# A change to a kernel

A Trainium2 kernel in raw Bass. Each change is traced through the code before it is run; then its result is given, and at the end why.

## The inputs

From the reference program:

~~~python
kernel_name = 'mk_cond_seq_d2_seqx_r4_2eda0f'
~~~

The reference program's inputs, by name, type and shape:

~~~text
x: float32 [128, 64, 256]
itok_B_0_2: int32 [128]
itok_B_0_15: int32 [128]
L0_cond_w1_nr: float32 [256, 256]
L0_cond_b1_nr: float32 [256]
L0_cond_w2_nr: float32 [256, 256]
L0_cond_b2_nr: float32 [256]
L0_cond_w1_tsr: float32 [256, 256]
L0_cond_b1_tsr: float32 [256]
L0_cond_w2_tsr: float32 [256, 256]
L0_cond_b2_tsr: float32 [256]
L0_cond_w1_sr: float32 [256, 512]
L0_cond_b1_sr: float32 [512]
L0_cond_w2_sr: float32 [512, 256]
L0_cond_b2_sr: float32 [256]
L0_cond_w3_sr: float32 [256, 256]
L0_cond_b3_sr: float32 [256]
L0_cond_gamma: float32 [256]
L0_cond_beta: float32 [256]
L1_cond_down_W: float32 [64, 256]
L1_cond_down_b: float32 [64]
L1_cond_up_W: float32 [256, 64]
L1_cond_up_b: float32 [256]
L1_cond_expert_W: float32 [16, 64, 64]
L1_cond_expert_b: float32 [16, 64]
L1_cond_domain_emb: float32 [16, 64]
L1_cond_ln_gamma: float32 [256]
L1_cond_ln_beta: float32 [256]
~~~

## The kernel

This version passes the check below.

~~~python
from contextlib import ExitStack
import concourse.bass as bass
from concourse import mybir
ALU = mybir.AluOpType
ACT = mybir.ActivationFunctionType
F32 = mybir.dt.float32
F32R = mybir.dt.float32r
I32 = mybir.dt.int32
U32 = mybir.dt.uint32
ET = mybir.EngineType
NB = 128
TOK = 64
D = 256
A = 64
E = 16
NV = E + 2
G = 4
NG = 35
NGMIN = 32
NS = NG * G
EPS = 1e-5
XB = 21
C_LTRI = 0
C_IOTA = 128
C_IOTA4 = C_IOTA + NS
C_ADD8 = C_IOTA4 + 4
C_B = C_ADD8 + 8
C_B2 = C_B + 1
C_ROWS = C_B2 + 1
C_END = C_ROWS + NS
V_B1 = 0
V_B2 = 8
V_B2SR = 14
V_G1 = 16
V_BE1 = 18
V_DB = 20
V_END = 21
W1OFF = {0: (0, 256), 1: (512, 256), 2: (1024, 512)}
SR = 2
LATE = 31
W1SEQ = (2, 0, 1)
PE_ORDER = [('L1', -1), ('XP0', -2), ('XP1', -2), ('HP1', -2), ('HP0', -2), ('L2', -1), ('EX0', -4), ('HT', -3), ('EX1', -4),
            ('T', 1)]
ACT_ORDER = [('Gf', -1), ('AB0', -2), ('AB1', -2), ('Th', 1), ('Gsr', 0), ('G2', -3), ('F', -5), ('TH', -2)]
DVE_ORDER = [('C0', -1), ('E1', -1), ('C1', -1), ('Hf', 0), ('BM0', -3), ('X21', -3), ('B2', -4), ('Tl', 2), ('D2', -4),
             ('Hsr', 1), ('Zl', -2), ('BM1', -3), ('BN1', 0), ('BN0', 0), ('AM', -3), ('AG', 0), ('X20', -2),
             ('E2', -3)]
POOL_ORDER = [('O', -4), ('R2', -2), ('R1', 1), ('S', 1)]
def routed_experts_kernel(nc, x, cd, cst, ident, vec, w1, w2t, w2, dn, we, upx, be, rows, out):
    with ExitStack() as ctx:
        def sb(name, shape, dt):
            return ctx.enter_context(nc.sbuf_tensor("sb_" + name, shape, dt))
        def sem(name):
            return ctx.enter_context(nc.semaphore(name))
        psT, psH0, psH1, psY0, psY1, psZ, psU0, psU1 = [
            ctx.enter_context(nc.psum_tensor("ps_" + n, [128, 512], F32))
            for n in ("T", "H0", "H1", "Y0", "Y1", "Z", "U0", "U1")]
        psH = (psH0, psH1)
        psY = (psY0, psY1)
        psU = (psU0, psU1)
        cds = sb("cd", [NB, 2], I32)
        csts = sb("cst", [128, C_END], F32)
        idn = sb("idn", [128, 128], F32)
        ones = sb("ones", [128, 128], F32)
        msk = sb("msk", [128, 8], I32)
        clsf = sb("clsf", [128, 1], F32)
        ohlt = sb("ohlt", [128, 8], F32)
        ai = sb("ai", [128, 8], I32)
        am = sb("am", [128, 8], I32)
        posj = sb("posj", [128, 8], F32)
        pos = sb("pos", [128, 1], F32)
        Vm = sb("Vm", [128, 5], F32)
        Msel = sb("Msel", [128, NS], F32)
        ri = sb("ri", [5, NS], I32)
        gi = sb("gi", [5, 36], I32)
        vecs = sb("vec", [128, V_END], F32)
        w1h = sb("w1h", [128, 2048], F32R)
        w1l = sb("w1l", [128, 2048], F32R)
        wt = sb("wt", [128, 4, 2, 2, D + A], F32R)
        l2h = sb("l2h", [128, 4, D], F32R)
        l2l = sb("l2l", [128, 4, D], F32R)
        b1t = sb("b1t", [128, 5, 4], F32)
        b2t = sb("b2t", [128, 4, 2], F32)
        dns = sb("dn", [128, 2, 2 * A], F32)
        g1 = sb("g1", [128, 2, A], F32)
        gc = sb("gc", [128, 2, A], F32)
        xtab = sb("xtab", [128, 2, D], F32R)
        cb = sb("cb", [128, 1], F32)
        upxs = sb("upx", [A + 2, D], F32)
        bes = sb("be", [A, 2 * E], F32)
        bcol = sb("bcol", [A + 2, NV], F32)
        ch = sb("ch", [NV, D], F32R)
        cl = sb("cl", [NV, D], F32R)
        utab = sb("utab", [128, NV, 2, D], F32R)
        rws = sb("rows", [128, 3, D], F32)
        nhalf = sb("nhalf", [128, 2], F32)
        tmp = sb("tmp", [128, 2], F32)
        xb = sb("xb", [128, XB, 2, D], F32)
        w1r = xb[:, 4:8, :, :].rearrange("p a b c -> p (a b c)")
        w2r = xb[:, 8:13, :, :].rearrange("p a b c -> p (a b) c")
        w2ts = xb[:, 13:16, :, :]
        wes = xb[0:A, 16:21, :, :].rearrange("p a b c -> p (a b c)")[:, 0:NV * 2 * A].rearrange(
            "p (a b) -> p a b", a=NV)
        xh = sb("xh", [128, 3, 2, D], F32R)
        xl = sb("xl", [128, 3, 2, D], F32R)
        hh = sb("hh", [128, 2, 2, D], F32R)
        hl = sb("hl", [128, 2, 2, D], F32R)
        h1h = sb("h1h", [128, 4, D], F32R)
        h1l = sb("h1l", [128, 4, D], F32R)
        st1 = sb("st1", [128, 2, 2, 6], F32)
        mv1 = sb("mv1", [128, 2, 2, 2], F32)
        ve1 = sb("ve1", [128, 2, 2], F32)
        rs1 = sb("rs1", [128, 3, 2], F32)
        t1 = sb("t1", [128, 3, 2, D], F32)
        ab = sb("ab", [128, 2, 2, 2 * A], F32)
        ss = sb("ss", [128, 2, 2, A], F32)
        th = sb("th", [128, 2, 2, 2, A], F32)
        p2 = sb("p2", [128, 2, 2, 3, A], F32R)
        p1 = sb("p1", [128, 2, 2, 3, A], F32R)
        x2 = sb("x2", [128, 2, 2, D], F32)
        st2 = sb("st2", [128, 2, 2, 6], F32)
        mv2 = sb("mv2", [128, 2, 2, 2], F32)
        ve2 = sb("ve2", [128, 2, 2], F32)
        rs2 = sb("rs2", [128, 2, 2], F32)
        nb2 = sb("nb2", [128, 2, 2], F32)
        zf = sb("zf", [128, 2, 2, D], F32)
        of = sb("of", [128, 2, 2, D], F32)
        s_cd, s_cst, s_idn, s_vec, s_dn, s_we, s_up, s_be, s_rw, s_w2t, s_w2, s_l2, s_c = [
            sem("ld_" + n) for n in "cd cst idn vec dn we up be rw w2t w2 l2 c".split()]
        s_w1 = [sem(f"ld_w1_{k}") for k in range(3)]
        s_x = [sem(f"ld_x{k}") for k in range(XB)]
        s_o = [sem(f"st_o{k}") for k in range(2)]
        done = {n: sem("d_" + n) for n in (
            "msk clsf ohlt vcol var rank ai am pos msel rows route ones nhalf zero "
            "b1p b2t g1 gm gc cb b1t w2g w1h0 w1h1 w1h2 w1l0 w1l1 w1l2 wth wtl xtab xlo w2gh w2gl "
            "l2h l2l bcol cps chi clo crow").split()}
        uP, uA, uV = [sem("u" + n) for n in "PAV"]
        pT, pL, pX, pZ, aT, aS, aG, aH, aZ, aF, vT, vS, vH, vE, vZ, vF, vB, qS, qR, qM, qO, q2 = [
            sem(n) for n in "pT pL pX pZ aT aS aG aH aZ aF vT vS vH vE vZ vF vB qS qR qM qO q2".split()]
        pY, pU, aB, vN, vA, vC, vX, vM, vW, vD, vO = [
            [sem(f"{n}{t}") for t in range(2)] for n in "pY pU aB vN vA vC vX vM vW vD vO".split()]
        block = ctx.enter_context(nc.Block())
        reason = "computed on the chip from comparisons, always in range"
        class Regs:
            def __init__(self, eng, et):
                self.eng, self.et, self.quads, self.flags, self.routed = eng, et, {}, {}, False
            def load(self, ap, lo, hi):
                if not self.routed:
                    self.routed = True
                    self.eng.wait_ge(done["route"], 1)
                _, v = nc.values_load_multi_w_load_instructions(
                    ap, engines=[self.et], min_val=lo, max_val=hi,
                    skip_runtime_bounds_check_because=reason)
                return v
            def cls(self, g):
                q = g // 4
                if q not in self.quads:
                    self.quads.pop(q - 3, None)
                    self.quads[q] = self.load(gi[2:3, 4 * q:4 * q + 4], 0, 3)
                return self.quads[q][g % 4]
            def live(self, g):
                if not self.flags:
                    v = self.load(gi[4:5, NGMIN:NGMIN + 4], 0, 1)
                    for k in range(NG - NGMIN):
                        self.flags[NGMIN + k] = v[k]
                return self.flags[g]
        def run(eng, regs, g, fn):
            if g < 0 or g >= NG:
                return
            regs.cls(g)
            if g >= NGMIN:
                with eng.If(regs.live(g) != 0):
                    fn(g)
            else:
                fn(g)
        def steps(eng, regs, order, stages, after):
            lags = [lag for _, lag in order]
            for it in range(-max(lags), NG - min(lags)):
                for name, lag in order:
                    g = it + lag
                    run(eng, regs, g, stages[name])
                    for fn in after.get((name, g), ()):
                        fn()
        def both(stages, **fns):
            for name, fn in fns.items():
                for t in range(2):
                    stages[f"{name}{t}"] = lambda g, fn=fn, t=t: fn(g, t)
            return stages
        @block.sync
        def _(sp):
            regs = Regs(sp, ET.SP)
            sp.dma_start(cds[:], cd[:]).then_inc(s_cd, 16)
            sp.dma_start(csts[:], cst[:]).then_inc(s_cst, 16)
            for k in W1SEQ:
                o, n = W1OFF[k]
                sp.dma_start(w1r[:, o:o + 2 * n], w1[:, o:o + 2 * n]).then_inc(s_w1[k], 16)
            def load(g):
                if g >= XB:
                    sp.wait_ge(pT, g - XB + 1)
                elif g == 4:
                    sp.wait_ge(done["b1p"], 1)
                    for k in range(3):
                        sp.wait_ge(done[f"w1l{k}"], 1)
                elif g == 8:
                    sp.wait_ge(done["wtl"], 1)
                    sp.wait_ge(done["l2l"], 1)
                elif g == 13:
                    sp.wait_ge(done["w2g"], 1)
                elif g == 16:
                    sp.wait_ge(uP, NV // 2)
                v = regs.load(ri[0:1, 4 * g:4 * g + 4], 0, NB - 1)
                for j in range(G):
                    sp.dma_start(xb[TOK * (j % 2):TOK * (j % 2) + TOK, g % XB, j // 2, :],
                                 x[bass.ds(v[j], 1), :, :].rearrange("a t d -> (a t) d")).then_inc(s_x[g % XB], 16)
            def store(g):
                if g < LATE:
                    sp.wait_ge(qO, g + 1)
                v = regs.load(ri[1:2, 4 * g:4 * g + 4], 0, NB + NS - 1)
                for j in range(G):
                    if g >= LATE and j % 2 == 0:
                        sp.wait_ge(vO[j // 2], g - LATE + 1)
                    sp.dma_start(out[bass.ds(v[j], 1), :, :].rearrange("a t d -> (a t) d"),
                                 of[TOK * (j % 2):TOK * (j % 2) + TOK, g % 2, j // 2, :]).then_inc(s_o[g % 2], 16)
            def last(g):
                sp.wait_ge(s_o[g % 2], 64 * (g // 2 + 1))
            run(sp, regs, 0, load)
            sp.dma_start(w2r[:, 6:10, :], w2[:, 6:10, :]).then_inc(s_l2, 16)
            run(sp, regs, 1, load)
            sp.dma_start(w2r[:, 0:6, :], w2[:, 0:6, :]).then_inc(s_w2, 16)
            sp.dma_start(w2ts, w2t[:].rearrange("p (a b c) -> p a b c", a=3, b=2)).then_inc(s_w2t, 16)
            for g in range(2, XB):
                run(sp, regs, g, load)
            for g in range(NG):
                run(sp, regs, g, store)
                run(sp, regs, XB + g, load)
            for g in range(NGMIN - 2, NG):
                run(sp, regs, g, last)
        @block.tensor
        def _(pe):
            regs = Regs(pe, ET.PE)
            doms = {}
            def w1ap(t, c, kc, m):
                o, n = W1OFF[c]
                return t[:, o + kc * n + 128 * m:o + kc * n + 128 * m + 128]
            pe.wait_ge(s_cst, 16)
            pe.wait_ge(done["ones"], 1)
            pe.wait_ge(done["ohlt"], 1)
            pe.matmul(psY0[:, 0:4], csts[:, C_LTRI:C_LTRI + 128], ohlt[:, 0:4], start=True, stop=True)
            pe.matmul(psY0[:, 4:8], ones[:], ohlt[:, 0:4], start=True, stop=True).then_inc(done["rank"], 1)
            pe.wait_ge(done["vcol"], 1)
            pe.wait_ge(done["var"], 1)
            pe.wait_ge(done["msel"], 1)
            pe.matmul(psY1[0:5, 0:NS], Vm[:], Msel[:], start=True, stop=True).then_inc(done["rows"], 1)
            pe.wait_ge(s_vec, 16)
            pe.wait_ge(s_dn, 16)
            for kc in range(2):
                pe.matmul(psU1[:, 0:1], dns[:, kc, :], vecs[:, V_BE1 + kc:V_BE1 + kc + 1],
                          start=(kc == 0), stop=(kc == 1))
            pe.wait_ge(done["g1"], 1)
            for kc in range(2):
                last = pe.matmul(psU1[:, 64:128], ones[:], g1[:, kc, :], start=(kc == 0), stop=(kc == 1))
            last.then_inc(done["gm"], 1)
            def prep_b():
                for c in W1SEQ:
                    pe.wait_ge(s_w1[c], 16)
                    for m in range(W1OFF[c][1] // 128):
                        col = 2 * c + m
                        for kc in range(2):
                            last = pe.matmul(psT[:, col:col + 1], w1ap(w1r, c, kc, m),
                                             vecs[:, V_B2 + 2 * c + kc:V_B2 + 2 * c + kc + 1],
                                             start=(kc == 0), stop=(kc == 1))
                last.then_inc(done["b1p"], 1)
            def prep_w2g():
                pe.wait_ge(done["gc"], 1)
                pe.wait_ge(done["cb"], 1)
                pe.wait_ge(s_w2t, 16)
                for c in range(3):
                    for m in range(2):
                        for kc in range(2):
                            last = pe.matmul(psU1[:, 128 + 64 * (2 * c + m):192 + 64 * (2 * c + m)],
                                             w2ts[:, c, kc, 128 * m:128 * m + 128], gc[:, kc, :],
                                             start=(kc == 0), stop=(kc == 1))
                last.then_inc(done["w2g"], 1)
            def prep_u(k):
                ps = psU0 if k % 2 == 0 else psZ
                if k == 0:
                    pe.wait_ge(s_we, 16)
                    pe.wait_ge(s_up, 16)
                if k >= 2:
                    pe.wait_ge(uV, k - 1)
                if k < NV // 2:
                    for i in range(2):
                        last = pe.matmul(ps[:, 256 * i:256 * i + 256], wes[:, 2 * k + i, :], upxs[0:A, :],
                                         start=True, stop=True)
                    last.then_inc(uP, 1)
                else:
                    pe.wait_ge(done["bcol"], 1)
                    pe.matmul(ps[0:NV, 0:D], bcol[:], upxs[:], start=True, stop=True).then_inc(done["cps"], 1)
            def T(g):
                if g == 0:
                    pe.wait_ge(s_idn, 16)
                    pe.wait_ge(done["b1t"], 1)
                if g < T_OF_XP or g >= NGMIN:
                    pe.wait_ge(s_x[g % XB], 64 * (g // XB + 1))
                pe.wait_ge(vT, g)
                for kc in range(2):
                    for t in range(2):
                        last = pe.transpose(psT[:, 256 * kc + 128 * t:256 * kc + 128 * t + 128],
                                            xb[:, g % XB, t, 128 * kc:128 * kc + 128], idn[:])
                last.then_inc(pT, 1)
            def l1chunk(g, c, bank, j, m, inc, wait=None):
                o = psH[bank][:, 256 * j:256 * j + 256]
                if wait:
                    pe.wait_ge(*wait)
                k = 0
                for kc in range(2):
                    for wa, xa in ((w1h, xh), (w1l, xh), (w1h, xl)):
                        last = pe.matmul(o, w1ap(wa, c, kc, m), xa[:, g % 3, kc, :], start=(k == 0), stop=(k == 5))
                        k += 1
                if inc:
                    last.then_inc(pL, inc)
            def L1(g):
                if g == 0:
                    for k in range(3):
                        pe.wait_ge(done[f"w1l{k}"], 1)
                c = regs.cls(g)
                with pe.If(c == SR):
                    l1chunk(g, SR, g % 2, 0, 0, 0, (vT, g + 1))
                    l1chunk(g, SR, g % 2, 1, 1, 1)
                    l1chunk(g, SR, 1 - g % 2, 0, 2, 0, (vH, g))
                    l1chunk(g, SR, 1 - g % 2, 1, 3, 1)
                with pe.Else():
                    with pe.If(c == 1):
                        l1chunk(g, 1, g % 2, 0, 0, 0, (vT, g + 1))
                        l1chunk(g, 1, g % 2, 1, 1, 3)
                    with pe.Else():
                        l1chunk(g, 0, g % 2, 0, 0, 0, (vT, g + 1))
                        l1chunk(g, 0, g % 2, 1, 1, 3)
            def L2(g):
                with pe.If(regs.cls(g) == SR):
                    pe.wait_ge(done["l2l"], 1)
                    pe.wait_ge(vS, 2 * g + 2)
                    for m in range(2):
                        k = 0
                        for kc in range(4):
                            for wa, ha in ((l2h, h1h), (l2l, h1h), (l2h, h1l)):
                                last = pe.matmul(psH[g % 2][:, 256 * m:256 * m + 256],
                                                 wa[:, kc, 128 * m:128 * m + 128],
                                                 ha[:, kc, :], start=(k == 0), stop=(k == 11))
                                k += 1
                    last.then_inc(pL, 1)
            T_OF_XP, EX_OF_XP = 3, -2
            tabs = []
            def on_xp(g, t):
                waits = [(aB[t], g)] if g else [(done["xlo"], 1)]
                h = g + T_OF_XP
                if h < NGMIN and t == 0:
                    waits.append((s_x[h % XB], 64 * (h // XB + 1)))
                if t == 1:
                    waits.append((vH, g + 1))
                return waits
            def XP(g, t):
                yt = psY[t][:, 0:2 * D].rearrange("p (a b) -> p a b", a=2)
                waits = on_xp(g, t)
                if t == 0 and g + EX_OF_XP >= 0 and g < NGMIN:
                    h = g + EX_OF_XP
                    tabs[:] = regs.load(ri[3:4, 4 * h:4 * h + 4], 0, NV - 1)
                for kc in range(2):
                    o = yt[:, :, 0:128] if kc == 0 else psY[t][:, 128:384]
                    for xa in (xh, xl):
                        if waits:
                            pe.wait_ge(*waits.pop(0))
                        last = pe.matmul(o, xa[:, g % 3, kc, 128 * t:128 * t + 128], xtab[:, kc, :],
                                         start=(kc == 0 and xa is xh), stop=False, skip_group_check=True)
                last.then_inc(pX, 1)
            def HP(g, t):
                if g == 0:
                    pe.wait_ge(done["wtl"], 1)
                    pe.wait_ge(done["w2gl"], 1)
                    pe.wait_ge(done["zero"], 6)
                c = regs.cls(g)
                k = 0
                for kc in range(2):
                    for ha, i in ((hh, 1), (hh, 0), (hl, 0)):
                        if k == 2 and t == 0 and 1 <= g + EX_OF_XP and g < NGMIN:
                            pe.wait_ge(vX[0], g + EX_OF_XP)
                        if k == 5 and t == 0 and 0 <= g + EX_OF_XP and g < NGMIN:
                            pe.wait_ge(vZ, g + EX_OF_XP + 1)
                        last = pe.matmul(psY[t][:, 0:D + A], ha[:, g % 2, kc, 128 * t:128 * t + 128],
                                         wt[:, bass.ds(c, 1), i, kc, :], start=False, stop=(k == 5),
                                         skip_group_check=True)
                        k += 1
                last.then_inc(pY[t], 1)
            def HT(g):
                pe.wait_ge(aH, 2 * g + 2)
                if g == 0:
                    pe.wait_ge(done["clo"], 1)
                for t in range(2):
                    last = pe.transpose(psZ[:, 128 * t:128 * t + 128],
                                        th[:, g % 2, t, :, :].rearrange("p a b -> p (a b)"), idn[:])
                    if t == 0 and 1 <= g - 1 < NGMIN + EX_OF_XP and g < NGMIN:
                        pe.wait_ge(vX[1], g - 1)
                last.then_inc(pZ, 1)
            def EX(g, t):
                if g == 0:
                    pe.wait_ge(s_c, 16 * 4)
                    pe.wait_ge(done["w2gl"], 1)
                if g - EX_OF_XP < NGMIN:
                    v = tabs[2 * t:2 * t + 2]
                    if t == 1 and g + 1 >= NGMIN:
                        pe.wait_ge(vX[t], g)
                else:
                    v = regs.load(ri[3:4, 4 * g + 2 * t:4 * g + 2 * t + 2], 0, NV - 1)
                    pe.wait_ge(vX[t], g)
                    pe.wait_ge(vZ, g + 1)
                for h in range(2):
                    for i, pa in ((0, p2), (1, p1)):
                        last = pe.matmul(psU[t][:, 0:D],
                                         pa[:, g % 2, t, :, :].rearrange("p a b -> p (a b)")[:, 64 * h:64 * h + 128],
                                         utab[:, bass.ds(v[h], 1), i, :],
                                         start=(h == 0 and i == 0), stop=(h == 1 and i == 1))
                last.then_inc(pU[t], 1)
            stages = both({"L1": L1, "T": T, "L2": L2, "HT": HT}, XP=XP, HP=HP, EX=EX)
            prep_u(0)
            prep_u(1)
            prep_b()
            after = {("L1", 0): [lambda: prep_u(2), lambda: prep_u(3), prep_w2g],
                     ("L2", 0): [lambda: prep_u(4), lambda: prep_u(5)],
                     ("L1", 1): [lambda: prep_u(6), lambda: prep_u(7)],
                     ("HP0", 0): [lambda: prep_u(8), lambda: prep_u(9)]}
            steps(pe, regs, PE_ORDER, stages, after)
        @block.scalar
        def _(act):
            regs = Regs(act, ET.Activation)
            act.dma_start(idn[:], ident[:]).then_inc(s_idn, 16)
            act.dma_start(vecs[:], vec[:]).then_inc(s_vec, 16)
            act.wait_ge(done["nhalf"], 1)
            act.activation(tmp[:], nhalf[:], ACT.Gelu)
            for k in W1SEQ:
                o, n = W1OFF[k]
                act.wait_ge(s_w1[k], 16)
                act.activation(w1h[:, o:o + 2 * n], w1r[:, o:o + 2 * n], ACT.Copy).then_inc(done[f"w1h{k}"], 1)
            def Th(g):
                act.wait_ge(pT, g + 1)
                if g >= 3:
                    act.wait_ge(pX, 2 * g - 4)
                c = regs.cls(g)
                for kc in range(2):
                    last = act.activation(xh[:, g % 3, kc, :], psT[:, 256 * kc:256 * kc + 256], ACT.Identity,
                                          bias=b2t[:, bass.ds(c, 1), kc:kc + 1].rearrange("p a b -> p (a b)"))
                last.then_inc(aT, 1)
            def gelu(o, ps, bias):
                act.activation(o, ps, ACT.Gelu, bias=bias)
                return act.activation(ps, ps, ACT.Gelu, bias=bias)
            def Gsr(g):
                with act.If(regs.cls(g) == SR):
                    for i in range(2):
                        bank = psH[(g + i) % 2]
                        act.wait_ge(pL, 3 * g + 1 + i)
                        for j in range(2):
                            m = 2 * i + j
                            last = gelu(h1h[:, m, :], bank[:, 256 * j:256 * j + 256], b1t[:, 4, m:m + 1])
                        last.then_inc(aS, 1)
                with act.Else():
                    act.sem_inc(aS, 2)
            def Gf(g):
                if g >= 2:
                    for t in range(2):
                        act.wait_ge(pY[t], g - 1)
                act.wait_ge(pL, 3 * g + 3)
                c = regs.cls(g)
                for m in range(2):
                    last = gelu(hh[:, g % 2, m, :], psH[g % 2][:, 256 * m:256 * m + 256],
                                b1t[:, bass.ds(c, 1), m:m + 1].rearrange("p a b -> p (a b)"))
                last.then_inc(aG, 1)
            def AB(g, t):
                act.wait_ge(vC[t], g + 1)
                if g >= 2:
                    act.wait_ge(qS, g - 1)
                act.activation(ab[:, g % 2, t, :], psY[t][:, D:D + 2 * A], ACT.Copy).then_inc(aB[t], 1)
            def TH(g):
                act.wait_ge(qR, g + 1)
                act.wait_ge(qS, g + 1)
                if g >= 2:
                    act.wait_ge(pZ, g - 1)
                for t in range(2):
                    act.activation(th[:, g % 2, t, :, :], ss[:, g % 2, t, None, :].to_broadcast([128, 2, A]), ACT.Copy,
                                   scale=rs1[:, g % 3, t:t + 1]).then_inc(aH, 1)
            def G2(g):
                act.wait_ge(pZ, g + 1)
                if g >= 2:
                    for t in range(2):
                        act.wait_ge(pU[t], g - 1)
                zv = psZ[:, 0:256].rearrange("p (t h c) -> p t h c", t=2, h=2)
                act.activation(p2[:, g % 2, :, 0::2, :], zv, ACT.Gelu, bias=cb[:])
                act.activation(zv, zv, ACT.Gelu, bias=cb[:]).then_inc(aZ, 1)
            def F(g):
                if g >= LATE:
                    return
                act.wait_ge(vB, g + 1)
                if g >= 2:
                    act.wait_ge(q2, g - 1)
                for t in range(2):
                    last = act.activation(zf[:, g % 2, t, :], x2[:, g % 2, t, :], ACT.Identity,
                                          scale=rs2[:, g % 2, t:t + 1], bias=nb2[:, g % 2, t:t + 1])
                last.then_inc(aF, 1)
            def prep_x():
                act.wait_ge(s_idn, 16)
                act.wait_ge(done["gc"], 1)
                for kc in range(2):
                    act.activation(xtab[:, kc, 0:128], idn[:], ACT.Copy)
                act.activation(xtab[:, :, 128:192], gc[:], ACT.Copy).then_inc(done["xtab"], 1)
            def prep_w():
                act.wait_ge(s_w2, 16)
                act.activation(wt[:, 0:3, 0, :, 0:D], w2r[:, 0:6, :].rearrange("p (a b) c -> p a b c", a=3),
                               ACT.Copy).then_inc(done["wth"], 1)
            def prep_l2():
                act.wait_ge(s_l2, 16)
                act.activation(l2h[:], w2r[:, 6:10, :], ACT.Copy).then_inc(done["l2h"], 1)
            def prep_g():
                act.wait_ge(done["w2g"], 1)
                act.activation(wt[:, 0:3, 0, :, D:D + A],
                               psU1[:, 128:512].rearrange("p (a b c) -> p a b c", a=3, b=2),
                               ACT.Copy).then_inc(done["w2gh"], 1)
            def prep_u(k):
                ps = psU0 if k % 2 == 0 else psZ
                if k < NV // 2:
                    act.wait_ge(uP, k + 1)
                    act.activation(utab[:, 2 * k:2 * k + 2, 0, :], ps[:].rearrange("p (a b) -> p a b", a=2),
                                   ACT.Copy).then_inc(uA, 1)
                else:
                    act.wait_ge(done["cps"], 1)
                    act.activation(ch[:], ps[0:NV, 0:D], ACT.Copy).then_inc(done["chi"], 1)
            stages = both({"TH": TH, "Gsr": Gsr, "Th": Th, "G2": G2, "Gf": Gf, "F": F}, AB=AB)
            prep_x()
            prep_u(0)
            prep_u(1)
            after = {("Th", 0): [prep_l2],
                     ("Gsr", 0): [lambda: prep_u(2), lambda: prep_u(3), prep_w, prep_g],
                     ("Gf", 0): [lambda: prep_u(4), lambda: prep_u(5)],
                     ("Gsr", 1): [lambda: prep_u(6), lambda: prep_u(7), lambda: prep_u(8), lambda: prep_u(9)]}
            steps(act, regs, ACT_ORDER, stages, after)
        @block.vector
        def _(dve):
            regs = Regs(dve, ET.DVE)
            def mark(ins, name):
                ins.then_inc(done[name], 1)
            dve.memset(msk[:, 0:4], -1)
            mark(dve.memset(msk[:, 4:8], -4), "msk")
            mark(dve.memset(ones[:], 1.0), "ones")
            mark(dve.memset(nhalf[:], -0.5), "nhalf")
            dve.memset(Vm[:, 4:5], 1.0)
            dve.memset(b1t[:, 3, 0:2], 0.0)
            dve.memset(b2t[:, 3, :], 0.0)
            dve.memset(gi[:, 35:36], 0)
            dve.wait_ge(s_cd, 16)
            dve.wait_ge(s_cst, 16)
            mark(dve.tensor_scalar(clsf[:], cds[:, 0:1].bitcast(U32), 3.0, None, ALU.min), "clsf")
            mark(dve.tensor_scalar(posj[:, 0:1], cds[:, 1:2], -1.0, float(E), ALU.max, ALU.min), "vcol")
            dve.wait_ge(done["clsf"], 1)
            dve.tensor_scalar(ohlt[:, 4:8], csts[:, C_IOTA4:C_IOTA4 + 4], clsf[:], None, ALU.is_gt)
            mark(dve.tensor_scalar(ohlt[:, 0:4], csts[:, C_IOTA4:C_IOTA4 + 4], clsf[:], None, ALU.is_equal), "ohlt")
            dve.tensor_copy(Vm[:, 2:3], clsf[:])
            dve.tensor_copy(Vm[:, 0:1], csts[:, C_B:C_B + 1])
            dve.wait_ge(done["vcol"], 1)
            mark(dve.tensor_scalar(Vm[:, 3:4], posj[:, 0:1], 1.0, None, ALU.add), "var")
            dve.wait_ge(done["rank"], 1)
            mark(dve.tensor_tensor(ai[:], psY0[:, 0:8], csts[:, C_ADD8:C_ADD8 + 8], ALU.add), "ai")
            dve.wait_ge(done["ai"], 1)
            dve.wait_ge(done["msk"], 1)
            mark(dve.tensor_tensor(am[:], ai[:], msk[:], ALU.bitwise_and), "am")
            dve.wait_ge(done["am"], 1)
            dve.wait_ge(done["ohlt"], 1)
            mark(dve.scalar_tensor_tensor(out=posj[:], in0=am[:], scalar=0.0, in1=ohlt[:],
                                          op0=ALU.add, op1=ALU.mult, accum_out=pos[:]), "pos")
            dve.wait_ge(done["pos"], 1)
            dve.tensor_scalar(Vm[:, 1:2], csts[:, C_B2:C_B2 + 1], pos[:], None, ALU.subtract)
            mark(dve.tensor_scalar(Msel[:], csts[:, C_IOTA:C_IOTA + NS], pos[:], None, ALU.is_equal), "msel")
            dve.wait_ge(done["rows"], 1)
            dve.tensor_tensor(ri[:], psY1[0:5, 0:NS], csts[0:5, C_ROWS:C_ROWS + NS], ALU.add)
            mark(dve.tensor_copy(gi[:, 0:35], psY1[0:5, 0:NS:4]), "route")
            dve.wait_ge(s_vec, 16)
            mark(dve.tensor_copy(b2t[:, 0:3, :], vecs[:, V_B2:V_B2 + 6].rearrange("p (a b) -> p a b", a=3)), "b2t")
            dve.wait_ge(s_dn, 16)
            for kc in range(2):
                last = dve.tensor_scalar(g1[:, kc, :], dns[:, kc, 0:A], vecs[:, V_G1 + kc:V_G1 + kc + 1], None, ALU.mult)
            mark(last, "g1")
            def prep_w1(k):
                o, n = W1OFF[k]
                dve.wait_ge(done[f"w1h{k}"], 1)
                mark(dve.tensor_tensor(w1l[:, o:o + 2 * n], w1r[:, o:o + 2 * n], w1h[:, o:o + 2 * n].bitcast(F32),
                                       ALU.subtract), f"w1l{k}")
            def prep_b():
                dve.tensor_copy(b1t[:, 2, 0:2], vecs[:, V_B2SR:V_B2SR + 2])
                dve.wait_ge(done["b1p"], 1)
                dve.tensor_tensor(b1t[:, 0:2, 0:2], vecs[:, V_B1:V_B1 + 4].rearrange("p (a b) -> p a b", a=2),
                                  psT[:, 0:4].rearrange("p (a b) -> p a b", a=2), ALU.subtract)
                mark(dve.tensor_tensor(b1t[:, 4, :], vecs[:, V_B1 + 4:V_B1 + 8], psT[:, 4:8], ALU.subtract), "b1t")
            def prep_c():
                dve.wait_ge(done["gm"], 1)
                dve.wait_ge(done["g1"], 1)
                for kc in range(2):
                    last = dve.scalar_tensor_tensor(out=gc[:, kc, :], in0=psU1[:, 64:128], scalar=-1.0 / D,
                                                    in1=g1[:, kc, :], op0=ALU.mult, op1=ALU.add)
                mark(last, "gc")
                mark(dve.tensor_tensor(cb[:], psU1[:, 0:1], vecs[:, V_DB:V_DB + 1], ALU.add), "cb")
            def Tl(g):
                dve.wait_ge(aT, g + 1)
                c = regs.cls(g)
                for kc in range(2):
                    last = dve.scalar_tensor_tensor(
                        out=xl[:, g % 3, kc, :], in0=psT[:, 256 * kc:256 * kc + 256],
                        scalar=b2t[:, bass.ds(c, 1), kc:kc + 1].rearrange("p a b -> p (a b)"),
                        in1=xh[:, g % 3, kc, :].bitcast(F32), op0=ALU.add, op1=ALU.subtract)
                last.then_inc(vT, 1)
            def hsplit(o, ps, h):
                return dve.tensor_tensor(o, ps, h.bitcast(F32), ALU.subtract)
            def Hsr(g):
                with dve.If(regs.cls(g) == SR):
                    for i in range(2):
                        dve.wait_ge(aS, 2 * g + 1 + i)
                        hsplit(h1l[:, 2 * i:2 * i + 2, :], psH[(g + i) % 2][:].rearrange("p (a b) -> p a b", a=2),
                               h1h[:, 2 * i:2 * i + 2, :]).then_inc(vS, 1)
                with dve.Else():
                    dve.sem_inc(vS, 2)
            def Hf(g):
                dve.wait_ge(aG, g + 1)
                hsplit(hl[:, g % 2, :, :], psH[g % 2][:].rearrange("p (a b) -> p a b", a=2),
                       hh[:, g % 2, :, :]).then_inc(vH, 1)
            def BN(g, t):
                if g == 0:
                    dve.wait_ge(s_rw, 16)
                dve.wait_ge(pY[t], g + 1)
                dve.bn_stats(st1[:, g % 2, t, :], psY[t][:, 0:D]).then_inc(vN[t], 1)
            def AG(g):
                for t in range(2):
                    dve.wait_ge(vN[t], g + 1)
                    dve.bn_aggr(mv1[:, g % 2, t, :], st1[:, g % 2, t, :]).then_inc(vA[t], 1)
            def E1(g):
                for t in range(2):
                    dve.wait_ge(vA[t], g + 1)
                dve.tensor_scalar(ve1[:, g % 2, :], mv1[:, g % 2, :, 1], EPS, None, ALU.add).then_inc(vE, 1)
            def C(g, t):
                dve.wait_ge(vA[t], g + 1)
                if g >= 3:
                    dve.wait_ge(vX[t], g - 2)
                dve.scalar_tensor_tensor(out=t1[:, g % 3, t, :], in0=psY[t][:, 0:D],
                                         scalar=mv1[:, g % 2, t, 0:1], in1=rws[:, 0, :],
                                         op0=ALU.subtract, op1=ALU.mult).then_inc(vC[t], 1)
            def Zl(g):
                dve.wait_ge(aZ, g + 1)
                dve.tensor_tensor(p1[0:A, g % 2, :, 0::2, :],
                                  psZ[0:A, 0:256].rearrange("p (t h c) -> p t h c", t=2, h=2),
                                  p2[0:A, g % 2, :, 0::2, :].bitcast(F32), ALU.subtract).then_inc(vZ, 1)
            def X2(g, t):
                dve.wait_ge(pU[t], g + 1)
                dve.wait_ge(vC[t], g + 1)
                dve.wait_ge(qR, g + 1)
                if 2 <= g < LATE + 2:
                    dve.wait_ge(aF, g - 1)
                dve.scalar_tensor_tensor(out=x2[:, g % 2, t, :], in0=t1[:, g % 3, t, :],
                                         scalar=rs1[:, g % 3, t:t + 1], in1=psU[t][:, 0:D],
                                         op0=ALU.mult, op1=ALU.add).then_inc(vX[t], 1)
            def BM(g, t):
                dve.wait_ge(vX[t], g + 1)
                dve.bn_stats(st2[:, g % 2, t, :], x2[:, g % 2, t, :]).then_inc(vM[t], 1)
            def AM(g):
                for t in range(2):
                    dve.wait_ge(vM[t], g + 1)
                    dve.bn_aggr(mv2[:, g % 2, t, :], st2[:, g % 2, t, :]).then_inc(vW[t], 1)
            def E2(g):
                for t in range(2):
                    dve.wait_ge(vW[t], g + 1)
                dve.tensor_scalar(ve2[:, g % 2, :], mv2[:, g % 2, :, 1], EPS, None, ALU.add).then_inc(vF, 1)
            def B2(g):
                if g >= LATE:
                    return
                dve.wait_ge(qM, g + 1)
                dve.scalar_tensor_tensor(out=nb2[:, g % 2, :], in0=mv2[:, g % 2, :, 0], scalar=-1.0,
                                         in1=rs2[:, g % 2, :], op0=ALU.mult, op1=ALU.mult).then_inc(vB, 1)
            def D2(g):
                if g < LATE:
                    return
                dve.wait_ge(qM, g + 1)
                if g < LATE + 2:
                    dve.wait_ge(q2, g - 1)
                for t in range(2):
                    dve.scalar_tensor_tensor(out=zf[:, g % 2, t, :], in0=x2[:, g % 2, t, :],
                                             scalar=mv2[:, g % 2, t, 0:1], in1=rws[:, 1, :],
                                             op0=ALU.subtract, op1=ALU.mult).then_inc(vD[t], 1)
                dve.wait_ge(s_o[g % 2], 64 * (g // 2))
                for t in range(2):
                    dve.wait_ge(vD[t], g - LATE + 1)
                    dve.scalar_tensor_tensor(out=of[:, g % 2, t, :], in0=zf[:, g % 2, t, :],
                                             scalar=rs2[:, g % 2, t:t + 1], in1=rws[:, 2, :],
                                             op0=ALU.mult, op1=ALU.add).then_inc(vO[t], 1)
            def prep_x():
                dve.wait_ge(done["xtab"], 1)
                mark(dve.tensor_tensor(xtab[:, :, 192:256], gc[:], xtab[:, :, 128:192].bitcast(F32), ALU.subtract),
                     "xlo")
            def prep_w():
                dve.wait_ge(done["wth"], 1)
                for c in range(3):
                    last = dve.tensor_tensor(wt[:, c, 1, :, 0:D], w2r[:, 2 * c:2 * c + 2, :],
                                             wt[:, c, 0, :, 0:D].bitcast(F32), ALU.subtract)
                mark(last, "wtl")
                dve.wait_ge(s_be, 16)
                dve.memset(bcol[A:A + 2, :], 1.0)
                dve.tensor_copy(bcol[0:A, 0:1], bes[:, E:E + 1])
                dve.tensor_copy(bcol[0:A, NV - 1:NV], bes[:, 2 * E - 1:2 * E])
                mark(dve.tensor_tensor(bcol[0:A, 1:E + 1], bes[:, 0:E], bes[:, E:2 * E], ALU.add), "bcol")
            def prep_g():
                dve.wait_ge(done["w2gh"], 1)
                for c in range(3):
                    last = dve.tensor_tensor(wt[:, c, 1, :, D:D + A],
                                             psU1[:, 128 + 128 * c:256 + 128 * c].rearrange("p (a b) -> p a b", a=2),
                                             wt[:, c, 0, :, D:D + A].bitcast(F32), ALU.subtract)
                mark(last, "w2gl")
            def prep_u(k):
                ps = psU0 if k % 2 == 0 else psZ
                if k < NV // 2:
                    dve.wait_ge(uA, k + 1)
                    dve.tensor_tensor(utab[A:128, 2 * k:2 * k + 2, 0, :],
                                      ps[A:128, :].rearrange("p (a b) -> p a b", a=2),
                                      utab[A:128, 2 * k:2 * k + 2, 0, :].bitcast(F32), ALU.subtract).then_inc(uV, 1)
                else:
                    dve.wait_ge(done["chi"], 1)
                    mark(dve.tensor_tensor(cl[:], ps[0:NV, 0:D], ch[:].bitcast(F32), ALU.subtract), "clo")
            stages = both({"Hf": Hf, "Hsr": Hsr, "Tl": Tl, "Zl": Zl, "AG": AG, "E1": E1, "AM": AM, "E2": E2, "B2": B2, "D2": D2},
                          BN=BN, C=C, X2=X2, BM=BM)
            prep_w1(W1SEQ[0])
            prep_c()
            prep_w1(W1SEQ[1])
            prep_w1(W1SEQ[2])
            prep_x()
            prep_u(0)
            prep_u(1)
            prep_b()
            after = {("Hsr", 0): [lambda: prep_u(2), lambda: prep_u(3), prep_w, prep_g],
                     ("Hf", 0): [lambda: prep_u(4), lambda: prep_u(5)],
                     ("Hsr", 1): [lambda: prep_u(6), lambda: prep_u(7), lambda: prep_u(8), lambda: prep_u(9)]}
            steps(dve, regs, DVE_ORDER, stages, after)
        @block.gpsimd
        def _(pool):
            regs = Regs(pool, ET.Pool)
            pool.dma_start(dns[:], dn[:].rearrange("p (a b) -> p a b", a=2)).then_inc(s_dn, 16)
            pool.dma_start(wes[:], we[:].rearrange("p (a b) -> p a b", a=NV)).then_inc(s_we, 16)
            pool.dma_start(upxs[:], upx[:]).then_inc(s_up, 16)
            pool.dma_start(bes[:], be[:]).then_inc(s_be, 16)
            pool.dma_start(rws[:].rearrange("p a b -> p (a b)"),
                           rows[:].rearrange("a b -> (a b)")[None, :].to_broadcast([128, 3 * D])).then_inc(s_rw, 16)
            n = 0
            fills = [(p1[:], 0.0), (p2[:], 0.0), (wt[:, 3, :, :, :], 0.0), (utab[A:128, :, 1, :], 0.0)]
            fills += [(p1[r:r + 1, :, :, 0::2, :], 1.0) for r in (A, A + 32)]
            for dst, val in fills:
                if n:
                    pool.wait_ge(done["zero"], n)
                pool.memset(dst.bitcast(F32), val).then_inc(done["zero"], 1)
                n += 1
            pool.wait_ge(done["zero"], n)
            pool.wait_ge(done["l2h"], 1)
            pool.tensor_tensor(l2l[:], w2r[:, 6:10, :], l2h[:].bitcast(F32), ALU.subtract).then_inc(done["l2l"], 1)
            def copy_u(a, b):
                pool.wait_ge(uA, b)
                pool.dma_start(utab[0:A, 2 * a:2 * b, 1, :], utab[0:A, 2 * a:2 * b, 0, :]).then_inc(s_c, 16)
            def copy_c():
                pool.wait_ge(done["clo"], 1)
                pool.dma_start(utab[A:A + 1, :, 1, :], ch[:]).then_inc(s_c, 16)
                pool.dma_start(utab[A + 32:A + 33, :, 1, :], cl[:]).then_inc(s_c, 16)
            pool.wait_ge(done["nhalf"], 1)
            def S(g):
                for t in range(2):
                    pool.wait_ge(aB[t], g + 1)
                if g >= 2:
                    pool.wait_ge(aH, 2 * g - 2)
                pool.tensor_tensor(ss[:, g % 2, :, :], ab[:, g % 2, :, 0:A], ab[:, g % 2, :, A:2 * A],
                                   ALU.add).then_inc(qS, 1)
            def R1(g):
                pool.wait_ge(vE, g + 1)
                pool.tensor_tensor(rs1[:, g % 3, :], ve1[:, g % 2, :], nhalf[:], ALU.pow).then_inc(qR, 1)
            def R2(g):
                pool.wait_ge(vF, g + 1)
                pool.tensor_tensor(rs2[:, g % 2, :], ve2[:, g % 2, :], nhalf[:], ALU.pow).then_inc(qM, 1)
            def O(g):
                if g >= LATE:
                    return
                pool.wait_ge(aF, g + 1)
                if g >= 2:
                    pool.wait_ge(s_o[g % 2], 64 * (g // 2))
                bc = [128, 2, D]
                pool.tensor_tensor(of[:, g % 2, :, :], zf[:, g % 2, :, :], rws[:, 1, None, :].to_broadcast(bc),
                                   ALU.mult).then_inc(q2, 1)
                pool.wait_ge(q2, g + 1)
                pool.tensor_tensor(of[:, g % 2, :, :], of[:, g % 2, :, :], rws[:, 2, None, :].to_broadcast(bc),
                                   ALU.add).then_inc(qO, 1)
            copy_u(0, 4)
            copy_u(4, 9)
            copy_c()
            steps(pool, regs, POOL_ORDER, {"S": S, "R1": R1, "R2": R2, "O": O}, {})
def _layout(inputs):
    import numpy as np
    def get(n):
        return np.asarray(inputs[n])
    def chunks(w):
        return np.concatenate(list(w.reshape(-1, 128, w.shape[1])), axis=1)
    a = {}
    a["x"] = get("x")
    a["cd"] = np.stack([get("itok_B_0_2"), get("itok_B_0_15")], axis=1)
    cst = np.zeros((128, C_END), np.float32)
    i = np.arange(128)
    cst[:, C_LTRI:C_LTRI + 128] = i[:, None] < i[None, :]
    cst[:, C_IOTA:C_IOTA + NS] = np.arange(NS)
    cst[:, C_IOTA4:C_IOTA4 + 4] = np.arange(4)
    cst[:, C_ADD8 + 4:C_ADD8 + 8] = G - 1
    cst[:, C_B] = i
    cst[:, C_B2] = i - NB
    cst[1, C_ROWS:C_ROWS + NS] = NB + np.arange(NS)
    a["cst"] = cst
    a["ident"] = np.eye(128, dtype=np.float32)
    def cols(n):
        return get(n).reshape(-1, 128).T
    a["vec"] = np.concatenate(
        [cols("L0_cond_b1_nr"), cols("L0_cond_b1_tsr"), cols("L0_cond_b1_sr"),
         cols("L0_cond_b2_nr"), cols("L0_cond_b2_tsr"), cols("L0_cond_b3_sr"), cols("L0_cond_b2_sr"),
         cols("L0_cond_gamma"), cols("L0_cond_beta"),
         np.concatenate([get("L1_cond_down_b")] * 2)[:, None]], axis=1)
    a["w1"] = np.concatenate([chunks(get("L0_cond_w1_" + n)) for n in ("nr", "tsr", "sr")], axis=1)
    last = [get("L0_cond_w2_nr"), get("L0_cond_w2_tsr"), get("L0_cond_w3_sr")]
    a["w2t"] = np.concatenate([chunks(w.T) for w in last], axis=1)
    a["w2"] = np.concatenate([chunks(w) for w in last + [get("L0_cond_w2_sr")]], axis=1).reshape(128, 10, D)
    dn = get("L1_cond_down_W").T
    a["dn"] = chunks(np.concatenate([dn, dn], axis=1))
    we = get("L1_cond_expert_W").transpose(1, 0, 2)
    one = np.eye(A, dtype=np.float32)[:, None, :]
    we = np.concatenate([one, we, one], axis=1)
    a["we"] = np.concatenate([we, we], axis=2).reshape(A, NV * 2 * A)
    a["upx"] = np.concatenate([get("L1_cond_up_W").T, get("L1_cond_up_b")[None], get("L0_cond_beta")[None]], axis=0)
    a["be"] = np.concatenate([get("L1_cond_expert_b").T, get("L1_cond_domain_emb").T], axis=1)
    a["rows"] = np.stack([get("L0_cond_gamma"), get("L1_cond_ln_gamma"), get("L1_cond_ln_beta")], axis=0)
    return {k: np.ascontiguousarray(v) for k, v in a.items()}
_ORDER = ["x", "cd", "cst", "ident", "vec", "w1", "w2t", "w2", "dn", "we", "upx", "be", "rows"]
def kernel(**inputs):
    import concourse.bacc as _bacc
    from concourse import mybir as _mybir
    from concourse.bass_utils import run_bass_kernel_spmd as _run
    nc = _bacc.Bacc("TRN2", target_bir_lowering=False, num_devices=1)
    arrays = {"in_" + k: v for k, v in _layout(inputs).items()}
    args = [nc.dram_tensor("in_" + n, arrays["in_" + n].shape, _mybir.dt.from_np(arrays["in_" + n].dtype),
                           kind="ExternalInput").ap() for n in _ORDER]
    out = nc.dram_tensor("out", (NB + NS, TOK, D), F32, kind="ExternalOutput").ap()
    routed_experts_kernel(nc, *args, out)
    r = _run(nc, [arrays], core_ids=[0])
    return r.results[0]["out"][:NB]
~~~

## The check

Each version is built for the chip and then run in the instruction-level simulator with its race detector on. The run must end, and the outputs must be finite and agree with the reference within bounds. A version can fail by a data race, a semaphore race, a deadlock, NaN or inf, wrong values, a read of memory that it has not written, or a refusal by the build. The simulator fills memory that was never written with NaN and refuses most reads of bytes that still belong to an earlier tile. The race detector takes semaphore waits and drains, with what follows from them, as order. Queue order serves between TensorE's matmuls and transposes, except in the row-tile case below; on another engine it does not order a compute instruction's write after an earlier compute instruction's read, whatever the distance. It also counts as data races, when nothing orders them, two engines on one PSUM bank and 32-partition quadrant, reads included; two matmuls from different row tiles of one tiling mode into one bank and quadrant; and two Pool instructions in which different Q7 cores both read or both write the same 16 partitions, the cores being counted from each operand's start partition. A wait on an engine's compute instruction covers its earlier compute instructions. Most reads of SBUF or PSUM bytes last written under another tensor's name are refused, padding included.

## Change 1, to the kernel above

~~~diff
--- before.py
+++ after.py
@@ -37,6 +37,7 @@
 V_END = 21
 W1OFF = {0: (0, 256), 1: (512, 256), 2: (1024, 512)}
 SR = 2
+AHEAD = 27
 LATE = 31
 W1SEQ = (2, 0, 1)
 PE_ORDER = [('L1', -1), ('XP0', -2), ('XP1', -2), ('HP1', -2), ('HP0', -2), ('L2', -1), ('EX0', -4), ('HT', -3), ('EX1', -4),
@@ -228,11 +229,11 @@
             run(sp, regs, 1, load)
             sp.dma_start(w2r[:, 0:6, :], w2[:, 0:6, :]).then_inc(s_w2, 16)
             sp.dma_start(w2ts, w2t[:].rearrange("p (a b c) -> p a b c", a=3, b=2)).then_inc(s_w2t, 16)
-            for g in range(2, XB):
+            for g in range(2, AHEAD):
                 run(sp, regs, g, load)
             for g in range(NG):
                 run(sp, regs, g, store)
-                run(sp, regs, XB + g, load)
+                run(sp, regs, AHEAD + g, load)
             for g in range(NGMIN - 2, NG):
                 run(sp, regs, g, last)
         @block.tensor
@@ -337,18 +338,33 @@
                         l1chunk(g, 0, g % 2, 0, 0, 0, (vT, g + 1))
                         l1chunk(g, 0, g % 2, 1, 1, 3)
             def L2(g):
+                h = g - 1
+                wait = (vZ, h + EX_OF_XP + 1) if 0 <= h + EX_OF_XP and g < NGMIN else None
                 with pe.If(regs.cls(g) == SR):
+                    if 0 <= h and g < NGMIN:
+                        hp_last(h)
                     pe.wait_ge(done["l2l"], 1)
                     pe.wait_ge(vS, 2 * g + 2)
                     for m in range(2):
                         k = 0
                         for kc in range(4):
                             for wa, ha in ((l2h, h1h), (l2l, h1h), (l2h, h1l)):
+                                if m == 1 and k == 11 and wait:
+                                    pe.wait_ge(*wait)
                                 last = pe.matmul(psH[g % 2][:, 256 * m:256 * m + 256],
                                                  wa[:, kc, 128 * m:128 * m + 128],
                                                  ha[:, kc, :], start=(k == 0), stop=(k == 11))
                                 k += 1
                     last.then_inc(pL, 1)
+                if 0 <= h and g < NGMIN:
+                    with pe.Else():
+                        hp_last(h, wait)
+            def hp_last(g, wait=None):
+                if wait:
+                    pe.wait_ge(*wait)
+                c = regs.cls(g)
+                pe.matmul(psY[0][:, 0:D + A], hl[:, g % 2, 1, 0:128], wt[:, bass.ds(c, 1), 0, 1, :], start=False,
+                          stop=True, skip_group_check=True).then_inc(pY[0], 1)
             T_OF_XP, EX_OF_XP = 3, -2
             tabs = []
             def on_xp(g, t):
@@ -384,8 +400,8 @@
                     for ha, i in ((hh, 1), (hh, 0), (hl, 0)):
                         if k == 2 and t == 0 and 1 <= g + EX_OF_XP and g < NGMIN:
                             pe.wait_ge(vX[0], g + EX_OF_XP)
-                        if k == 5 and t == 0 and 0 <= g + EX_OF_XP and g < NGMIN:
-                            pe.wait_ge(vZ, g + EX_OF_XP + 1)
+                        if k == 5 and t == 0 and g + 1 < NGMIN:
+                            return
                         last = pe.matmul(psY[t][:, 0:D + A], ha[:, g % 2, kc, 128 * t:128 * t + 128],
                                          wt[:, bass.ds(c, 1), i, kc, :], start=False, stop=(k == 5),
                                          skip_group_check=True)
~~~

### Trace

1. The hunks, in order:
 - `AHEAD = 27` is added. It is a loop constant.
 - The SP loops run `load` for 2..26 before the first store, then pair store(g) with load(27+g). This touches xb slots, `s_x`, `pT`, `s_o` and SP registers.
 - `L2(g)` takes over the last matmul of HP(g-1, 0) through a new `hp_last`, inside If and Else. This touches psY0, hl, wt, `pY[0]` and `vZ`.
 - `HP` loses its `vZ` wait at k == 5 and instead returns there for t == 0 and g+1 < NGMIN.

2. SP, slot reuse. Load 21 goes to slot 0 and waits `pT >= 1`; load 26 goes to slot 5 and waits `pT >= 6`; load 34 goes to slot 13 and waits `pT >= 14`. The wait `pT, g - XB + 1` is unchanged and still uses XB, so T(g-21) has read the slot. The wait on `s_x` for T's group came earlier on PE, so the second batch of 64 cannot be mistaken for the first. The reuse closes.

3. SP, can the longer lead deadlock? Store 0 now follows load 26, which needs T(5), at PE iteration 4. Before it on PE come L1(3), XP(2), HP(2), L2(3), EX(0) and HT(1). O(0) and O(1) do not wait for `s_o`; only O(2), at Pool iteration 6, does. S(6) and R1(6) precede that, and T(5) needs nothing later. In the middle, load(27+g) waits for T(g+6), at PE iteration g+5, which needs HT(g+2) and so S(g+2), at Pool iteration g+1 after O(g-3). O(g-3) needs store g-5, already issued. The first O held by store g+1 is O(g+3), so no cycle forms. At the end, load 34 follows store 7 and needs T(13); the same slack applies.

4. SP registers. After loads 0..26 the quads held are {4,5,6}. Store 0 adds 0, load 28 swaps 4 for 7, store 4 adds 1, load 32 swaps 5 for 8, and store 8 adds 2, giving {0,1,2,6,7,8}. The former order also peaks at six quads ({0,1,2,6,7,8} at g = 11). There is no growth.

5. Is the moved matmul the same one? In HP the loop gives k = 5 as kc = 1, `(hl, 0)`, t = 0: `hl[:, g%2, 1, 0:128]` times `wt[:, c, 0, 1, :]` into `psY[0][:,0:320]`. `hp_last` has these operands, with start False and stop True. HP(g,0) returns for g = 0..30; L2(g) calls it for h = 0..30. Each gets one `pY[0]` increment, and HP(31..34) make theirs inside HP. The counts match.

6. Placement and control flow. PE_ORDER has HP0 (-2) and then L2 (-1), so L2(h+1) follows HP0(h) in one iteration. After HP0(0), `prep_u(8)` and `prep_u(9)` intervene, but they write psU0 and psZ, not psY0. `pe.Else()` directly follows the If body, and exactly one branch issues the matmul. `regs.cls(h)` inside the If reads a quad that is still held, since only q-3 is popped, so no load lands inside the branch.

7. Can the SR path stall? `hp_last(h)` is first in the branch, so `pY[0]` does not wait for `vS`. The `vZ` wait at m = 1, k = 11 asks for Zl(h-2), fed by G2(h-2) on ACT at iteration h+1. Before it, Gsr(h+1) needs only L1(h+1), and Gf(h) needs L2(h). The pL increment of L2(h+1) is needed first by Gf(h+1), one ACT iteration later. No cycle.

8. Where did the `vZ` wait go? The removed lines were `if k == 5 and t == 0 and 0 <= g + EX_OF_XP and g < NGMIN:` with `pe.wait_ge(vZ, g + EX_OF_XP + 1)`, active for HP g = 2..31, with values 1..30. In L2 the wait is `(vZ, h + EX_OF_XP + 1)` if `0 <= h + EX_OF_XP and g < NGMIN`, so active for L2 g = 3..31, h = 2..30, with values 1..29. Value 30 belonged to HP(31). HP(31) does not return early (32 < 32 is false) and now has no `vZ` wait; L2(32) sets `wait` to None and skips `hp_last`.

9. Does anyone need value 30? At iteration 33 EX0 runs g = 29. `g - EX_OF_XP < NGMIN` is 31 < 32, so it takes `tabs` and issues no `vZ` wait; for t = 1, `g + 1 >= NGMIN` is 30 >= 32, also false. It reads `p2[:, 1, ...]` and `p1[:, 1, ...]`, written by G2(29) and Zl(29). The last `vZ` wait on PE is 29, in L2(31), covering Zl(28).

10. Could another wait order them? Zl(29) is in DVE iteration 31, after Hf(31) and Hsr(32).
 - `(vH, 32)` in XP1(31) covers Hf(31), which comes before Zl(29).
 - `(vX[0], 29)` in HP0(31) covers X2(28,0), in DVE iteration 30.
 - `(aB[0], 31)` and `(aB[1], 31)` cover AB(30), which precedes G2(29) in ACT iteration 32 and waits for C(30), which opens DVE iteration 31.
 - If group 32 is live, L1(32) waits `vT >= 33`, which is Tl(32) in DVE iteration 30. L2(32), in its SR branch, waits for Hsr(32), immediately before Zl(29) in DVE_ORDER.

 Hence nothing places G2(29) or Zl(29) before EX0(29), and group 29 always runs. The engines run independently unless a semaphore stands between them, as the Trainium skill's architecture page states.

11. Further consequence: HT(30), next in iteration 33, writes psZ, which Zl(29) and G2(29) read. Its only new DVE wait is `(vX[1], 29)`, for X2(28,1), early in DVE iteration 31 and before Zl(29). That gives a second unordered pair, on one PSUM bank. EX(30) onward wait for `vZ` themselves, so the hole is at this boundary alone.

12. Weighing: the SP lead, the moved matmul and the counts hold. The dropped `vZ >= 30` leaves EX(29)'s reads of p1 and p2 unordered with their writers on every schedule, and HT(30) unordered with the reads of psZ. Wrong values could follow if the timing is unlucky, but the race detector sees the missing order first. The forecast is a data race.

Verdict before the run: it fails with a data race (chance of passing: 4 in 100).

### Result

The version failed with a data race.

~~~text
RaceCondition: Single-core race (core 0)
READ(sb_p2) without proper synchronization with prior op WRITE(sb_p2) which is Activation instruction #523, but this READ is only synchronized with Activation instructions through #522.
Prior Instruction I-12639 : ACT Activation wait:S[pU1]>=28 out=[dt.float32r@sb_p2_set+384:[[768, 128], [192, 2], [128, 2], [1, 64]]] in=[dt.float32@ps_Z_set:[[512, 128], [1, 256]], dt.float32@sb_cb_set:[[1, 128], [1, 1]], 1, 0] func=ActivationFunctionType.Gelu 
Current Instruction I-9355 :  PE Matmult out=[dt.float32@ps_U0_set:[[512, 128], [1, 256]]] in=[dt.float32r@sb_utab_set:R[PE_tmp_9353][[9216, 128], [1, 256]], dt.float32r@sb_p2_set+384:[[768, 128], [1, 128]]] start_tensor_calc=True stop_tensor_calc=False tile_size=(128, 128) tile_position=(0, 0) 
~~~

## Trying a fix

Steps 8 to 10 found this fault. `sb_p2_set+384` is slot 1, t = 0; `wait:S[pU1]>=28` marks instruction #523 as G2(29), and the Matmult into `ps_U0_set` is EX0(29). PE again needs `vZ >= 30` before EX0(29) and HT(30), at the unmoved k = 5 matmul of HP(31, 0).

~~~diff
--- before.py
+++ after.py
@@ -403,4 +403,6 @@
                         if k == 5 and t == 0 and g + 1 < NGMIN:
                             return
+                        if k == 5 and t == 0 and g < NGMIN:
+                            pe.wait_ge(vZ, g + EX_OF_XP + 1)
                         last = pe.matmul(psY[t][:, 0:D + A], ha[:, g % 2, kc, 128 * t:128 * t + 128],
                                          wt[:, bass.ds(c, 1), i, kc, :], start=False, stop=(k == 5),
~~~

After the early return, the new condition holds only for g = 31, so HP0(31) waits for `vZ >= 30` before EX0(29) and HT(30). Zl(29) waited for `aZ`, so both the p1 and p2 writers are covered. The original kernel had this same wait at this place, so no new cycle is expected. L2 keeps values 1 to 29. The remaining risk is a fault in the longer SP lead that the stop at group 29 hid; steps 2 to 4 argue against it. Chance of passing: 92 in 100.

The patched version passed the check.

The run confirms that the patched version passes the check; it was not run on a chip. The patch cures the fault: `vZ >= 30` again precedes EX0(29) and HT(30). It gives up the later wait for group 31 alone, where HP(31, 0) holds its last matmul for Zl(29). The longer SP lead passed along with the rest, but no run tested that hunk alone. A wait in EX(29), before its first matmul, would also serve.

## Why change 1 failed

The deciding rule is in the Trainium skill's architecture page: engines run in parallel, and only semaphores order them. In the kernel before the change, the wait in HP0(31) protected these reads. It stood ahead of EX0(29) in the same PE iteration, and Zl(29) itself waits for G2(29) through `aZ`, so one wait covered both writers. A chip could multiply by stale p2 or p1 values; how often was not measured.

The trace in hindsight. The forecast was right. Steps 8 to 10 decided it. Step 9's "The last `vZ` wait on PE is 29" holds only up to EX0(29): EX(30) waits for `vZ >= 31`, as step 11 implies.

Step 11 is false in part: "psZ, which Zl(29) and G2(29) read" as a "second unordered pair". HT(30) first waits `aH >= 62`, which is TH(30), and TH(30) follows G2(29) in ACT iteration 32, so G2(29) is ordered before it. Only Zl(29) is left unordered with HT(30).

Step 12 repeats it: "HT(30) unordered with the reads of psZ" should name Zl(29)'s read alone. Its "EX(29)'s reads of p1 and p2" is also too wide: EX1(29) follows HT(30) on PE, so its p2 read is ordered by the same `aH` wait, while its p1 read is not. The patched version orders all of these, since HP0(31) waits `vZ >= 30` first. The failing run confirms the p2 pair at EX0(29) and is silent on psZ and p1.

To carry over. When a wait moves into another stage with a different group index and guard, list the old and new semaphore values up to the last group, and check that every consumer near the guard's boundary is still ordered after its writers, by that wait or by another chain of waits.
